# Grouped cross-attention with split float32r matmuls, then a gated FFN

A Trainium2 kernel in raw Bass, and a series of changes to it. Each change is traced through the code, then its result is given.

A preamble projects the context and the normalised input into keys and values for G groups, each operand split into a float32r high part and a remainder (`HI`, `LO`), and parks them in `k_park` and `v_park`. The main loop then runs groups, quads of four heads and batches: PE makes scores, value products and the output projection, ScalarE the exponentials and high parts, VectorE the row maxima, 32 by 32 transposes, reciprocals and remainders, and GpSimd further remainders. SP issues the printed transfers, among them the round trips of probabilities through `p_park` and of softmax reciprocals through `r_park`, with scores running `LEAD` steps ahead. The attention buffers in `att` take the SBUF space that the preamble buffers in `pre` gave up. Explicit semaphores order the work across engines; many are opened at 1, so that `steps(g, qd, t + 1)` stands for a step's own increment, and the last quad is interleaved with the layer norm, router and FFN.

## The inputs

The reference program's inputs, by name, type and shape:

~~~text
x: float32 [8, 128, 512]
ctx_4096: float32 [8, 128, 512]
L0_xattn_Wq: float32 [512, 4096]
L0_xattn_Wk: float32 [512, 512]
L0_xattn_Wv: float32 [512, 512]
L0_xattn_Wo: float32 [4096, 512]
L0_ffn_weight: float32 [512, 512]
L0_ffn_bias: float32 [512]
L0_ffn_gate_w: float32 [8, 512]
L0_ffn_in_channel_scale: float32 [8, 512]
L0_ffn_out_channel_scale: float32 [8, 512]
~~~

## The kernel

This version passes the check below. Parts that the changes do not touch are left out, as marked.

~~~python
import concourse.bass as bass
from concourse import mybir
from contextlib import ExitStack
HI, LO = 0, 1
TERMS = ((HI, HI), (HI, LO), (LO, HI))
def xattn_ffn(nc, x, ctx, wq, wk, wv, wo, ffn_w, ffn_b, gate_w, in_cs, out_cs, out):
    fp32 = mybir.dt.float32
    f32r = mybir.dt.float32r
    ALU = mybir.AluOpType
    ACT = mybir.ActivationFunctionType
    AX = mybir.AxisListType
    P = 128
    B, T, D = x.shape
    HC = D // P
    HEADS = wq.shape[1] // P
    G = wk.shape[1] // P
    QH = 4
    QUADS = HEADS // G // QH
    KEYS = 2 * T
    KC = KEYS // P
    E = gate_w.shape[0]
    HALF = 4
    NHALF = B // HALF
    UNITS = NHALF * QH
    PRE_UNITS = 2 * B + 2 * G * NHALF
    SCALE = float(P) ** -0.5
    EPS = 1e-5
    OS = 4
    LEAD = 3
    NB = KEYS // 32
    QB = P // 32
    es = ExitStack()
    with es:
        def sb(stack, name, shape, dt=fp32):
            return stack.enter_context(nc.sbuf_tensor(name, shape, dt))
        def sem(name):
            return es.enter_context(nc.semaphore(name))
        k_park = nc.dram_tensor("k_park", (G, P, B, 2, KEYS), fp32).ap()
        v_park = nc.dram_tensor("v_park", (G, P, B, 2, KC, P), fp32).ap()
        p_park = nc.dram_tensor("p_park", (4, QB, P, KC * QH * 32), fp32).ap()
        r_park = nc.dram_tensor("r_park", (4, P * QH), fp32).ap()
        xT = sb(es, "xT", [P, 2, HC, B * T], f32r)
        acc = sb(es, "acc", [P, B, D])
        wq_pair = sb(es, "wq_pair", [P, 2, HC, QH * P], f32r)
        raw_a = sb(es, "raw_a", [P, HC, D])
        raw_b = sb(es, "raw_b", [P, QH, D])
        ident = sb(es, "ident", [P, P])
        y = sb(es, "y", [P, 2, D])
        stats = sb(es, "stats", [P, 2, 6])
        mv = sb(es, "mv", [P, 2 * B, 2])
        vare = sb(es, "vare", [P, 2 * B])
        rstd0 = sb(es, "rstd0", [P, 2 * B])
        nwt = sb(es, "nwt", [P, 2 * B])
        nwt3 = sb(es, "nwt3", [P, 2 * B])
        rstd = sb(es, "rstd", [P, 2 * B])
        neg_half = sb(es, "neg_half", [P, 1])
        gate_raw = sb(es, "gate_raw", [P, D])
        scales = sb(es, "scales", [P, 2, D], f32r)
        nmax = sb(es, "nmax", [P, 2, 2])
        esum = sb(es, "esum", [P, 2, QH])
        rsum = sb(es, "rsum", [P, 2, QH])
        bias_b = sb(es, "bias_b", [P, D])
        gateT = sb(es, "gateT", [P, HC, E])
        with ExitStack() as pre:
            cT = sb(pre, "cT", [P, 2, HC, B * T], f32r)
            wv_pair = sb(pre, "wv_pair", [P, 2, HC, D], f32r)
            craw = sb(pre, "craw", [P, B, D])
            wk_pair = sb(pre, "wk_pair", [P, 2, HC, D], f32r)
            v_stage = sb(pre, "v_stage", [P, 2, G, 2, KC, P], f32r)
            k_stage = sb(pre, "k_stage", [P, 2, HALF, 2, QB, KC, 32], f32r)
        with ExitStack() as att:
            kg = sb(att, "kg", [P, B, 2, KEYS], f32r)
            qT = sb(att, "qT", [P, 2, QH, B * T], f32r)
            wo_pair = sb(att, "wo_pair", [P, 2, QH, D], f32r)
            vg = sb(att, "vg", [P, B, 2, KC, P], f32r)
            prob = sb(att, "prob", [P, 2, 2, KEYS])
            p_turned = sb(att, "p_turned", [P, 2, NB, QH, 32])
            p_high = sb(att, "p_high", [P, QB, KC, QH * 32], f32r)
            r_all = sb(att, "r_all", [P, 2, P, QH])
            p_low = sb(att, "p_low", [P, 2, QB, KC, QH * 32], f32r)
            oT = sb(att, "oT", [P, 2, QH, T], f32r)
            gmin = sb(att, "gmin", [P, 1])
            gbias = sb(att, "gbias", [P, 1])
            gfac = sb(att, "gfac", [P, B])
            gexp = sb(att, "gexp", [P, E])
            gsum = sb(att, "gsum", [P, 1])
            grec = sb(att, "grec", [P, 1])
            route3 = sb(att, "route3", [P, P])
# ... lines 89 to 94 left out
        bank = [es.enter_context(nc.psum_tensor(f"bank{i}", [P, 512], fp32)) for i in range(8)]
# ... lines 96 to 113 left out
        scales_hi, scales_ready, route3_zeroed = (
            sem("scales_hi"), sem("scales_ready"), sem("route3_zeroed"))
        wv_hi, wv_lo, wk_hi, wk_lo, wq_hi, wq_lo, wo_hi, wo_lo = (
            sem(n) for n in ("wv_hi", "wv_lo", "wk_hi", "wk_lo", "wq_hi", "wq_lo", "wo_hi", "wo_lo"))
        stats_ready, mv_ready, rstd_ready, rstd_step, y_ready = (
            sem(n) for n in ("stats_ready", "mv_ready", "rstd_ready", "rstd_step", "y_ready"))
        xt_ready, xt_hi, xt_lo, ct_ready, ct_hi, ct_lo = (
            sem(n) for n in ("xt_ready", "xt_hi", "xt_lo", "ct_ready", "ct_hi", "ct_lo"))
        proj_ready, proj_hi, proj_lo = sem("proj_ready"), sem("proj_hi"), sem("proj_lo")
        s_ready, max_ready, exp_ready, turned, p_parked, p_in, r_parked, r_in = (
            [sem(f"{n}{p}") for p in range(2)]
            for n in ("s_ready", "max_ready", "exp_ready", "turned", "p_parked", "p_in", "r_parked",
                      "r_in"))
        rsum_ready, o_scaled = sem("rsum_ready"), sem("o_scaled")
        p_hi, p_lo, av_ready, o_hi, o_lo, wo_ready, wo_free, acc_ready = (
            sem(n) for n in ("p_hi", "p_lo", "av_ready", "o_hi", "o_lo", "wo_ready", "wo_free",
                             "acc_ready"))
        sgn_step, sgn_ready, sgnt_ready, sgnt_copied, gatet_ready, gatet_copied = (
            sem(n) for n in ("sgn_step", "sgn_ready", "sgnt_ready", "sgnt_copied", "gatet_ready",
                             "gatet_copied"))
        yt_ready, yt_copied, logit_ready, gmin_ready, gbias_ready, gexp_ready, route_ready = (
            sem(n) for n in ("yt_ready", "yt_copied", "logit_ready", "gmin_ready", "gbias_ready",
                             "gexp_ready", "route_ready"))
# ... lines 137 to 146 left out
        def count(g, per_quad, qd, k):
            return g * (QUADS * per_quad) + (per_quad * qd + k)
        def quad_after(g, qd, k):
            return (g, qd + k) if qd + k < QUADS else (g + 1, qd + k - QUADS)
        def step_after(g, qd, t, k):
            return (g, qd, t + k) if t + k < B else (*quad_after(g, qd, 1), t + k - B)
        def pairs(g, qd, t):
            return g * (QUADS * B // 2) + (B // 2 * qd + t // 2 + 1)
        def head_cols(h):
            return slice(h * P, (h + 1) * P)
        def steps(g, qd, k):
            return g * (QUADS * B) + (B * qd + k + 1)
        def open_loop(engine, *semaphores):
            for s in semaphores:
                engine.sem_inc(s, 1)
        @block.sync
        def _(sp):
            wq_v = wq.rearrange("(c p) n -> p c n", p=P)
            wo_v = wo.rearrange("(h p) n -> p h n", p=P)
            def words(pair):
                return pair.bitcast(fp32)
            def load_x(b):
                sp.dma_start(acc[:, b, :], x[b]).then_inc(x_in[b], 16)
            def load_c(b):
                sp.dma_start(craw[:, b, :], ctx[b]).then_inc(c_in[b], 16)
            def load_wq(g, quad, c):
                cols = bass.ds(g * (QUADS * QH * P) + quad * QH * P, QH * P)
                sp.dma_start(raw_a[:, c, :], wq_v[:, c, cols]).then_inc(wq_in, 16)
            def load_wo(g, quad, h):
                head = bass.ds(g * (QUADS * QH) + quad * QH + h, 1)
                sp.dma_start(raw_b[:, h, :], wo_v[:, head, :].rearrange("p a n -> p (a n)")
                             ).then_inc(wo_in, 16)
            def load_k(g, b):
                sp.dma_start(words(kg[:, b, :, :]), k_park[g, :, b, :, :]).then_inc(k_in[b], 16)
            def load_v(g, b):
                sp.dma_start(words(vg[:, b, :, :, :]), v_park[g, :, b, :, :, :]).then_inc(v_in[b], 16)
            load_c(0)
# ... lines 184 to 196 left out
            for b in range(B):
                sp.wait_ge(proj_lo, 2 * b + 2)
                sp.dma_start(v_park[:, :, b].rearrange("g p s c k -> p g (s c k)"),
                             words(v_stage[:, b % 2]).rearrange("p g s c k -> p g (s c k)")
                             ).then_inc(v_parked[b % 2], 16)
                if b == 3:
                    sp.wait_ge(wv_lo, HC)
# ... lines 204 to 209 left out
            for part, src in enumerate((in_cs, out_cs)):
                for r in range(3):
                    sp.dma_start(y[32 * r:32 * r + E, part, :], src).then_inc(scales_in, 16)
            for u in range(G * NHALF):
                g, half = divmod(u, NHALF)
                sp.wait_ge(proj_lo, 2 * B + 2 * u + 2)
                sp.dma_start(k_park[g, :, half * HALF:(half + 1) * HALF].rearrange(
                    "p b s k -> p (b s k)"), words(k_stage[:, u % 2]).rearrange("p b s j c k -> p (b s j c k)")
                    ).then_inc(k_parked[u % 2], 16)
            sp.wait_ge(wq_lo, HC)
            for c in range(HC):
                load_wq(0, 1, c)
            for i in range(2):
                sp.wait_ge(v_parked[i], 16 * (B // 2))
                sp.wait_ge(k_parked[i], 16 * (G * NHALF // 2))
            sp.wait_ge(proj_ready, PRE_UNITS)
            def park_p(g, qd, t):
                for p in range(2):
                    sp.wait_ge(turned[p], steps(g, qd, t + 1))
                sp.dma_start(p_park[t % 4].rearrange("i (r j) e -> (i r) (j e)", j=QB),
                             p_turned[:, t % 2].rearrange("p k h q -> p (k h q)")
                             ).then_inc(p_parked[t % 2], 16)
                sp.wait_ge(rsum_ready, steps(g, qd, t + 1))
                sp.dma_start(r_park[t % 4].rearrange("(q h) -> q h", h=QH), rsum[:, t % 2]
                             ).then_inc(r_parked[t % 2], 16)
            def fetch_p(g, qd, t, first=False):
                sp.wait_ge(p_parked[t % 2], 16 * pairs(g, qd, t))
                if not first:
                    sp.wait_ge(av_ready, steps(g, qd, t - 1))
                sp.dma_start(words(p_low[:, t % 2]).rearrange("p i c q -> p i (c q)"),
                             p_park[t % 4].rearrange("i p e -> p i e")).then_inc(p_in[t % 2], 16)
            def fetch_r(g, qd, t, first=False):
                sp.wait_ge(r_parked[t % 2], 16 * pairs(g, qd, t))
                if not first:
                    sp.wait_ge(o_scaled, steps(g, qd, t - 2))
                sp.dma_start(r_all[:, t % 2].rearrange("p q h -> p (q h)"),
                             r_park[t % 4].rearrange("(a n) -> a n", a=1).broadcast_to((P, P * QH))
                             ).then_inc(r_in[t % 2], 16)
            for b in range(LEAD):
                load_k(0, b)
            for b in range(LEAD):
                load_v(0, b)
            park_p(0, 0, 0)
            fetch_p(0, 0, 0, first=True)
            fetch_r(0, 0, 0, first=True)
            park_p(0, 0, 1)
            load_k(0, LEAD)
            load_v(0, LEAD)
            fetch_p(0, 0, 1, first=True)
            def step(g, qd, t, last):
                final = last and qd == QUADS - 1
                first = g == 0 and qd == 0 and t == 0
                if not first and not (final and t + 1 >= B):
                    fetch_p(*step_after(g, qd, t, 1))
                if not (final and t + LEAD - 1 >= B):
                    park_p(*step_after(g, qd, t, LEAD - 1))
                if not (final and t + 1 >= B):
                    fetch_r(*step_after(g, qd, t, 1), first)
                if not final:
                    for h in {1: (0, 1), 5: (2,), 6: (3,)}.get(t, ()):
                        sp.wait_ge(wo_lo, count(g, QH, qd, QH))
                        load_wo(*quad_after(g, qd, 1), h)
                    ng, nqd = quad_after(g, qd, 1)
                    for c in {2: (0, 1), 3: (2,), 4: (3,)}.get(t, ()):
                        sp.wait_ge(wq_lo, count(ng, QH, nqd, QH))
                        if last:
                            sp.dma_start(raw_a[:, c, :], ffn_w[c * P:(c + 1) * P, :]).then_inc(ffn_in[c], 16)
                        else:
                            load_wq(*quad_after(g, qd, 2), c)
                if qd == QUADS - 1 and not last:
                    for p in range(2):
                        sp.wait_ge(s_ready[p], steps(g, qd, t + 1))
                    sp.wait_ge(av_ready, steps(g, qd, t + 1))
                    load_k(g + 1, t)
                    load_v(g + 1, t)
                if g == 0 and qd == 0 and LEAD + 1 + t < B:
                    load_k(0, LEAD + 1 + t)
                    load_v(0, LEAD + 1 + t)
            def group(g, last):
                for qd in range(QUADS):
                    for t in range(B):
                        step(g, qd, t, last)
            for g in range(G):
                group(g, g == G - 1)
            for b in range(B - 1):
                sp.wait_ge(out_ready, b + 1)
                sp.dma_start(out[b], acc[:, b, :]).then_inc(out_stored, 16)
            for i in range(2):
                cols = slice(i * (D // 2), (i + 1) * (D // 2))
                sp.wait_ge(half_out, i + 1)
                sp.dma_start(out[B - 1][:, cols], acc[:, B - 1, cols]).then_inc(out_stored, 16)
            sp.wait_ge(out_stored, 16 * (B + 1))
        @block.gpsimd
        def _(pool):
            open_loop(pool, p_lo)
            pool.memset(ident[:, :], 0.0).then_inc(zeroed, 1)
            pool.memset(neg_half[:, :], -0.5).then_inc(const_ready, 1)
            pool.memset(scales[:, :, :].bitcast(fp32), 0.0).then_inc(zeroed, 1)
            pool.wait_ge(zeroed, 1)
            pool.affine_select(out=ident[:, :], in_=ident[:, :], compare_op=ALU.not_equal, fill=1.0,
                               base=0, pattern=[[-1, P]], channel_multiplier=1
                               ).then_inc(const_ready, 1)
            def split_lo(pair, raw, c, hi_sem, hi_count, lo_sem):
                pool.wait_ge(hi_sem, hi_count)
                nc.gpsimd.tensor_tensor(pair[:, LO, c, :], raw[:, c, :], pair[:, HI, c, :],
                                        ALU.subtract).then_inc(lo_sem, 1)
            def make_rstd(i):
                sign = 1.0 if i < B else -1.0
                col = slice(i, i + 1)
                pool.wait_ge(mv_ready, i + 1)
                nc.gpsimd.tensor_scalar(vare[:, col], mv[:, i, 1:2], EPS, None, ALU.add
                                        ).then_inc(rstd_step, 1)
                pool.wait_ge(rstd_step, 3 * i + 1)
                nc.gpsimd.tensor_tensor(rstd0[:, col], vare[:, col], neg_half[:, :], ALU.pow
                                        ).then_inc(rstd_step, 1)
                pool.wait_ge(rstd_step, 3 * i + 2)
                nc.gpsimd.tensor_scalar(nwt[:, col], rstd0[:, col], rstd0[:, col], vare[:, col],
                                        ALU.mult, ALU.mult).then_inc(rstd_step, 1)
                pool.wait_ge(rstd_step, 3 * i + 3)
                nc.gpsimd.tensor_scalar(nwt3[:, col], nwt[:, col], -0.5 * sign, 1.5 * sign, ALU.mult,
                                        ALU.add).then_inc(rstd_ready, 1)
                pool.wait_ge(rstd_ready, 2 * i + 1)
                nc.gpsimd.tensor_tensor(rstd[:, col], rstd0[:, col], nwt3[:, col], ALU.mult
                                        ).then_inc(rstd_ready, 1)
            pool.wait_ge(const_ready, 2)
            for b in range(B):
                make_rstd(b)
# ... lines 337 to 340 left out
            def bias_add(b):
                pool.wait_ge(y_ready, B + b + 1)
                nc.gpsimd.tensor_tensor(acc[:, b], acc[:, b], bias_b[:, :], ALU.add
                                        ).then_inc(bias_added, 1)
            def ffn_add(b):
                pool.wait_ge(scaled_ready, b + 1)
                pool.wait_ge(bias_added, b + 1)
                nc.gpsimd.tensor_tensor(acc[:, b], acc[:, b], oscale[:, b % OS], ALU.add
                                        ).then_inc(out_ready, 1)
            def p_rest(g, qd, t):
                pool.wait_ge(p_hi, steps(g, qd, t + 1))
                part = p_low[:, t % 2].rearrange("p i c q -> p (i c q)")
                nc.gpsimd.tensor_tensor(part, part.bitcast(fp32),
                                        p_high[:, :].rearrange("p i c q -> p (i c q)"),
                                        ALU.subtract).then_inc(p_lo, 1)
            def wq_rest(g, qd, h):
                cols = head_cols(h)
                pool.wait_ge(wq_hi, count(g, QH, qd, h + 1))
                nc.gpsimd.tensor_tensor(wq_pair[:, LO, :, cols], raw_a[:, :, cols],
                                        wq_pair[:, HI, :, cols], ALU.subtract).then_inc(wq_lo, 1)
            def wo_rest(g, qd, h):
                pool.wait_ge(wo_hi, count(g, QH, qd, h + 1))
                nc.gpsimd.tensor_tensor(wo_pair[:, LO, h, :], raw_b[:, h, :], wo_pair[:, HI, h, :],
                                        ALU.subtract).then_inc(wo_lo, 1)
            def sgn(c):
                pool.wait_ge(ffn_in[c], 16)
                if c == 0:
                    pool.wait_ge(scales_ready, 1)
                else:
                    pool.wait_ge(sgn_ready, c)
                nc.gpsimd.tensor_scalar(y[:, 0], raw_a[:, c], 0.0, None, ALU.is_lt
                                        ).then_inc(sgn_step, 1)
                pool.wait_ge(sgn_step, 2 * c + 1)
                nc.gpsimd.tensor_scalar(raw_a[:, c], raw_a[:, c], 0.0, None, ALU.is_gt
                                        ).then_inc(sgn_step, 1)
                pool.wait_ge(sgn_step, 2 * c + 2)
                nc.gpsimd.tensor_tensor(raw_a[:, c], raw_a[:, c], y[:, 0], ALU.subtract
                                        ).then_inc(sgn_ready, 1)
            def step(g, qd, t, last):
                if t == 0:
                    for h in range(QH):
                        wo_rest(g, qd, h)
                p_rest(*step_after(g, qd, t, 1))
                if t >= B - 3 and not last:
                    wq_rest(*quad_after(g, qd, 2), t - (B - 3))
                if t == 1 and not (last and qd == QUADS - 1):
                    wq_rest(*quad_after(g, qd, 1), 3)
                if last and qd == QUADS - 2 and 3 <= t < 3 + HC:
                    sgn(t - 3)
            def final_step(t):
                g, qd = G - 1, QUADS - 1
                if t + 1 < B:
                    p_rest(g, qd, t + 1)
                make_rstd(B + t - 1)
                if t >= 2:
                    bias_add(t - 2)
                if t >= 4:
                    ffn_add(t - 4)
            def group(g, last):
                for qd in range(QUADS):
                    for t in range(B):
                        if last and qd == QUADS - 1 and t > 0:
                            final_step(t)
                        else:
                            step(g, qd, t, last)
# ... lines 406 to 409 left out
            for g in range(G - 1):
                group(g, False)
            pool.memset(route3[:, :], 0.0).then_inc(route3_zeroed, 1)
            pool.wait_ge(bias_in, 16)
            group(G - 1, True)
            make_rstd(2 * B - 1)
            pool.wait_ge(route_ready, B - 1)
            ffn_add(B - 4)
            bias_add(B - 2)
            ffn_add(B - 3)
            pool.wait_ge(route_ready, B)
            bias_add(B - 1)
            ffn_add(B - 2)
        @block.scalar
        def _(act):
            open_loop(act, *exp_ready, p_hi, o_hi)
            def copy(dst, src):
                return nc.scalar.activation(dst, src, ACT.Copy)
            def split_hi(pair, raw, c, sem_):
                copy(pair[:, HI, c, :], raw[:, c, :]).then_inc(sem_, 1)
            def xt_half(b):
                act.wait_ge(xt_ready, b + 1)
                copy(xT[:, HI, :, b * T:(b + 1) * T],
                     t_bank[0][:, :].rearrange("p (c t) -> p c t", c=HC)).then_inc(xt_hi, 1)
            def ct_half(b):
                act.wait_ge(ct_ready, b + 1)
                copy(cT[:, HI, :, b * T:(b + 1) * T],
                     t_bank[1][:, :].rearrange("p (c t) -> p c t", c=HC)).then_inc(ct_hi, 1)
# ... lines 438 to 443 left out
            for b in range(B):
                if b >= 2:
                    act.wait_ge(v_parked[b % 2], 16 * (b // 2))
                for kc in range(KC):
                    n = 2 * b + kc
                    if b + 1 < B:
                        (ct_half, xt_half)[kc](b + 1)
                    act.wait_ge(proj_ready, n + 1)
                    copy(v_stage[:, b % 2, :, HI, kc, :],
                         proj_bank[n % 2][:, :].rearrange("p (g d) -> p g d", g=G)
# ... lines 454 to 464 left out
            for u in range(G * NHALF):
                if 3 <= u < 6:
                    if u == 3:
                        act.wait_ge(scales_in, 96)
                        act.wait_ge(zeroed, 2)
                    rows = slice(32 * (u - 3), 32 * (u - 3) + E)
                    copy(scales[rows], y[rows]).then_inc(scales_hi, 1)
                if u >= 2:
                    act.wait_ge(k_parked[u % 2], 16 * (u // 2))
                for kc in range(KC):
                    n = 2 * B + 2 * u + kc
                    act.wait_ge(proj_ready, n + 1)
                    copy(k_stage[:, u % 2, :, HI, :, kc, :],
                         proj_bank[n % 2][:, :].rearrange("p (b r j) -> p b j r", b=HALF, j=QB)
                         ).then_inc(proj_hi, 1)
            for i in range(2):
                act.wait_ge(v_parked[i], 16 * (B // 2))
            def q_half(g, qd, u, first=False):
                half, h = divmod(u, QH)
                act.wait_ge(proj_ready, count(g, UNITS, qd, PRE_UNITS + u + 1))
                if not first:
                    act.wait_ge(s_ready[h // 2], steps(g, qd, HALF * (half + 1) - B))
                nc.scalar.activation(qT[:, HI, h, half * 512:(half + 1) * 512],
                                     proj_bank[u % 2][:, :], ACT.Copy, scale=SCALE
                                     ).then_inc(proj_hi, 1)
            def exps(g, qd, t, p, first=False):
                act.wait_ge(max_ready[p], steps(g, qd, t + 1))
                act.wait_ge(turned[p], steps(g, qd, t))
                if not first:
                    act.wait_ge(rsum_ready, steps(g, qd, t - 1))
                for j in range(2):
                    h = 2 * p + j
# ... lines 497 to 500 left out
            def p_half(g, qd, t, first=False):
                act.wait_ge(p_in[t % 2], 16 * pairs(g, qd, t))
                if not first:
                    act.wait_ge(av_ready, steps(g, qd, t))
# ... lines 505 to 526 left out
            def sgn_copy(c):
                act.wait_ge(sgnt_ready, c + 1)
                copy(sgnT[:, c, :], proj_bank[c % 2][:, :]).then_inc(sgnt_copied, 1)
            def routet_copy(b):
                act.wait_ge(routet_ready, b + 1)
                act.wait_ge(oscale_ready, b)
                copy(routeT[:, :], router_bank[b][:, 0:T]).then_inc(routet_copied, 1)
            def oscale_copy(b):
                act.wait_ge(oscale_ready, b + 1)
                if b >= OS:
                    act.wait_ge(out_ready, b - OS + 1)
                act.wait_ge(gfac_ready, b + 1)
                nc.scalar.activation(oscale[:, b % OS], oscale_bank[b][:, :], ACT.Copy,
                                     scale=gfac[:, b:b + 1]).then_inc(oscale_copied, 1)
            def z_half(b):
                act.wait_ge(z_ready, b + 1)
                if b >= 2:
                    act.wait_ge(ffn_ready, b - 1)
                copy(z_pair[:, b % 2, HI], router_bank[b][:, :].rearrange("p (c t) -> p c t", c=HC)
                     ).then_inc(z_hi, 1)
            def yt_copy(b):
                act.wait_ge(yt_ready, b + 1)
                if b >= 2:
                    act.wait_ge(z_ready, b - 1)
                    act.wait_ge(logit_ready, b - 1)
                copy(yT[:, b % 2], router_bank[b][:, :].rearrange("p (c t) -> p c t", c=HC)
                     ).then_inc(yt_copied, 1)
            def gate_exp(b):
                act.wait_ge(gbias_ready, b + 1)
                if b >= 1:
                    act.wait_ge(gsum_ready, b)
                nc.scalar.activation(gexp[:, :], router_bank[b][:, 0:E], ACT.Exp, bias=gbias[:, :],
                                     scale=rstd[:, B + b:B + b + 1]).then_inc(gexp_ready, 1)
            def step(g, qd, t, last):
                final, ahead = last and qd == QUADS - 1, step_after(g, qd, t, LEAD)
                if t == 0:
                    wo_half(g, qd, 0)
                    wo_half(g, qd, 1)
                    wo_half(g, qd, 2)
                o_half(g, qd, t)
                if t == 0:
                    wo_half(g, qd, 3)
                exps(*ahead, 0)
                p_half(*step_after(g, qd, t, 1))
                if t >= B - 3 and not last:
                    wq_half(*quad_after(g, qd, 2), t - (B - 3))
                if t == 1 and not final:
                    wq_half(*quad_after(g, qd, 1), 3)
                if not final:
                    q_half(*quad_after(g, qd, 1), t)
                exps(*ahead, 1)
                if final:
                    sgn_copy(0)
                    sgn_copy(1)
# ... lines 581 to 589 left out
            def final_step(t):
                g, qd = G - 1, QUADS - 1
                if t >= 3:
                    z_half(t - 3)
                    oscale_copy(t - 3)
                ffn_norm(t - 1)
                o_half(g, qd, t)
                if t >= 2:
                    gate_exp(t - 2)
                if t + LEAD < B:
                    exps(g, qd, t + LEAD, 0)
                if t == 1:
                    sgn_copy(2)
                    sgn_copy(3)
                if t + 1 < B:
                    p_half(g, qd, t + 1)
                if t + LEAD < B:
                    exps(g, qd, t + LEAD, 1)
                if t >= 2:
                    routet_copy(t - 2)
                yt_copy(t - 1)
            def group(g, last):
                for qd in range(QUADS):
                    for t in range(B):
                        if last and qd == QUADS - 1 and t > 0:
                            final_step(t)
                        else:
                            step(g, qd, t, last)
# ... lines 618 to 630 left out
            for g in range(G - 1):
                group(g, False)
            group(G - 1, True)
            z_half(B - 3)
            ffn_norm(B - 1)
            gate_exp(B - 2)
            oscale_copy(B - 3)
            yt_copy(B - 1)
            routet_copy(B - 2)
            z_half(B - 2)
            gate_exp(B - 1)
            oscale_copy(B - 2)
            routet_copy(B - 1)
            z_half(B - 1)
            oscale_copy(B - 1)
        @block.vector
        def _(dve):
            open_loop(dve, *max_ready, rsum_ready, *turned, o_lo, acc_ready)
            def subtract(dst, a, b):
                return nc.vector.tensor_tensor(dst, a, b, ALU.subtract)
            def layer_stats(i, b):
                nc.vector.bn_stats(stats[:, i % 2], acc[:, b, :]).then_inc(stats_ready, 1)
                dve.wait_ge(stats_ready, i + 1)
                nc.vector.bn_aggr(mv[:, i], stats[:, i % 2]).then_inc(mv_ready, 1)
            def layer_norm(i, b):
                dve.wait_ge(rstd_ready, 2 * i + 2)
                nc.vector.tensor_scalar(y[:, i % 2], acc[:, b, :], mv[:, i, 0:1], rstd[:, i:i + 1],
                                        ALU.subtract, ALU.mult).then_inc(y_ready, 1)
            def xt_rest(b):
                dve.wait_ge(xt_hi, b + 1)
                part = xT[:, :, :, b * T:(b + 1) * T]
                subtract(part[:, LO], t_bank[0][:, :].rearrange("p (c t) -> p c t", c=HC),
                         part[:, HI]).then_inc(xt_lo, 1)
            def ct_rest(b):
                dve.wait_ge(ct_hi, b + 1)
                part = cT[:, :, :, b * T:(b + 1) * T]
                subtract(part[:, LO], t_bank[1][:, :].rearrange("p (c t) -> p c t", c=HC),
                         part[:, HI]).then_inc(ct_lo, 1)
            ct_rest(0)
            dve.wait_ge(x_in[0], 16)
            layer_stats(0, 0)
            for c in range(HC):
                if c == 2:
                    dve.wait_ge(x_in[1], 16)
                    layer_stats(1, 1)
                    layer_norm(0, 0)
                dve.wait_ge(wv_hi, c + 1)
                subtract(wv_pair[:, LO, c, :], raw_a[:, c, :], wv_pair[:, HI, c, :]
                         ).then_inc(wv_lo, 1)
            xt_rest(0)
            layer_norm(1, 1)
            for b in range(B):
                for kc in range(KC):
                    n = 2 * b + kc
                    if b + 1 < B:
                        (ct_rest, xt_rest)[kc](b + 1)
                    if b + 2 < B:
                        if kc == 0:
                            dve.wait_ge(x_in[b + 2], 16)
                            layer_stats(b + 2, b + 2)
                        else:
# ... lines 692 to 707 left out
            def q_rest(g, qd, u):
                half, h = divmod(u, QH)
                dve.wait_ge(proj_hi, count(g, UNITS, qd, PRE_UNITS + u + 1))
                cols = slice(half * 512, (half + 1) * 512)
                nc.vector.scalar_tensor_tensor(qT[:, LO, h, cols], proj_bank[u % 2][:, :], SCALE,
                                               qT[:, HI, h, cols], ALU.mult, ALU.subtract
                                               ).then_inc(proj_lo, 1)
            def row_max(g, qd, t, p):
                dve.wait_ge(s_ready[p], steps(g, qd, t + 1))
                nc.vector.tensor_reduce(nmax[:, p], s_bank[p][:, :].rearrange(
                    "p (h k) -> p h k", h=2), AX.X, ALU.max, negate=True).then_inc(max_ready[p], 1)
            def row_recip(g, qd, t, first=False):
                for p in range(2):
                    dve.wait_ge(exp_ready[p], steps(g, qd, t + 1))
                if not first:
                    dve.wait_ge(r_parked[t % 2], 16 * pairs(g, qd, t) - 16)
                nc.vector.reciprocal(rsum[:, t % 2], esum[:, t % 2]).then_inc(rsum_ready, 1)
            def turn(g, qd, t, p, first=False):
                dve.wait_ge(exp_ready[p], steps(g, qd, t + 1))
                if not first:
                    dve.wait_ge(p_parked[t % 2], 16 * pairs(g, qd, t) - 16)
                nc.vector.transpose(
                    p_turned[:, t % 2, :, 2 * p:2 * p + 2, :].rearrange("p k h q -> p h k q"),
                    prob[:, p].rearrange("p h (k e) -> p h k e", e=32)).then_inc(turned[p], 1)
            def accumulate(g, qd, t):
                dve.wait_ge(wo_ready, steps(g, qd, t + 1))
                nc.vector.tensor_tensor(acc[:, t], wo_bank[:, :], acc[:, t], ALU.add
                                        ).then_inc(acc_ready, 1)
            def o_scale(g, qd, t):
                dve.wait_ge(av_ready, steps(g, qd, t + 1))
                dve.wait_ge(r_in[t % 2], 16 * pairs(g, qd, t))
                o = av_bank[:, :].rearrange("p (i h q) -> p i h q", i=QB, h=QH)
                nc.vector.tensor_tensor(o, o, r_all[:, t % 2].rearrange("p (i q) h -> p i h q", i=QB),
                                        ALU.mult).then_inc(o_scaled, 1)
            def o_rest(g, qd, t):
                dve.wait_ge(o_hi, steps(g, qd, t + 1))
                subtract(oT[:, LO].rearrange("p h (i q) -> p h i q", i=QB),
                         av_bank[:, :].rearrange("p (i h q) -> p h i q", i=QB, h=QH),
                         oT[:, HI].rearrange("p h (i q) -> p h i q", i=QB)).then_inc(o_lo, 1)
            def ffn_stats(b):
                dve.wait_ge(acc_ready, steps(G - 1, QUADS - 1, b + 1))
                layer_stats(B + b, b)
            def z_make(b):
# ... lines 751 to 759 left out
            def gate_max(b):
# ... lines 761 to 767 left out
                nc.vector.tensor_scalar(gbias[:, :], gmin[:, :], rstd[:, B + b:B + b + 1], -1.0, ALU.mult,
                                        ALU.mult).then_inc(gbias_ready, 1)
            def gate_route(b):
                dve.wait_ge(gexp_ready, b + 1)
# ... lines 772 to 774 left out
                nc.vector.tensor_scalar(blocks[:, 0:2, 0:E],
                                        gexp[:, :].unsqueeze(1).to_broadcast([P, 2, E]),
                                        1.0, None, ALU.mult).then_inc(route_hi, 1)
                dve.wait_ge(route_hi, b + 1)
                subtract(blocks[:, 2, 0:E], gexp[:, :], blocks[:, 0, 0:E]).then_inc(route_ready, 1)
            def gate_factor(b):
                nc.vector.tensor_reduce(gsum[:, :], gexp[:, :], AX.X, ALU.add).then_inc(gsum_ready, 1)
                dve.wait_ge(gsum_ready, b + 1)
                nc.vector.reciprocal(grec[:, :], gsum[:, :]).then_inc(grec_ready, 1)
                dve.wait_ge(grec_ready, b + 1)
                nc.vector.tensor_scalar(gfac[:, b:b + 1], grec[:, :], grec[:, :],
# ... lines 786 to 803 left out
            def step(g, qd, t, last):
                final, ahead = last and qd == QUADS - 1, step_after(g, qd, t, LEAD)
                o_scale(g, qd, t)
                row_max(*ahead, 0)
                o_rest(g, qd, t)
                turn(*ahead, 0)
                row_max(*ahead, 1)
                if not final:
                    q_rest(*quad_after(g, qd, 1), t)
                turn(*ahead, 1)
                row_recip(*ahead)
                if not final:
                    accumulate(g, qd, t)
            def final_step(t):
                g, qd = G - 1, QUADS - 1
                accumulate(g, qd, t - 1)
                if t >= 3:
                    z_make(t - 3)
                ffn_stats(t - 1)
                o_scale(g, qd, t)
                if t >= 2:
                    gate_max(t - 2)
                if t >= 3:
                    z_rest(t - 3)
                o_rest(g, qd, t)
                if t + LEAD < B:
                    row_max(g, qd, t + LEAD, 0)
                if t >= 2:
                    gate_route(t - 2)
                if t + LEAD < B:
                    row_max(g, qd, t + LEAD, 1)
                    turn(g, qd, t + LEAD, 0)
                if t >= 2:
                    gate_factor(t - 2)
                if t >= 3:
                    ffn_scale(t - 3)
                if t + LEAD < B:
                    turn(g, qd, t + LEAD, 1)
                    row_recip(g, qd, t + LEAD)
            def group(g, last):
                for qd in range(QUADS):
                    if last and qd == QUADS - 1:
                        dve.wait_ge(route3_zeroed, 1)
                    for t in range(B):
                        if last and qd == QUADS - 1 and t > 0:
                            final_step(t)
                        else:
                            step(g, qd, t, last)
            for u in range(QH):
                q_rest(0, 0, u)
            for t in range(LEAD):
                row_max(0, 0, t, 0)
                row_max(0, 0, t, 1)
                turn(0, 0, t, 0, first=t < 2)
                turn(0, 0, t, 1, first=t < 2)
                row_recip(0, 0, t, first=t < 2)
                q_rest(0, 0, QH + t)
            q_rest(0, 0, QH + LEAD)
# ... lines 862 to 883 left out
        def _(pe):
# ... lines 885 to 905 left out
            def ct_transpose(b):
                pe.wait_ge(c_in[b], 16)
                pe.wait_ge(ct_lo, b)
                for c in range(HC):
                    last = nc.tensor.transpose(t_bank[1][:, c * T:(c + 1) * T],
                                               craw[:, b, c * P:(c + 1) * P], ident[:, :])
                last.then_inc(ct_ready, 1)
            pe.wait_ge(const_ready, 2)
            ct_transpose(0)
            for b in range(B):
                for kc, (src, lo_sem) in enumerate(((cT, ct_lo), (xT, xt_lo))):
# ... lines 917 to 923 left out
                    product(proj_bank[n % 2][:, :],
# ... lines 925 to 928 left out
                            if n == 0 else {}
                            ).then_inc(proj_ready, 1)
                    if b + 1 < B:
                        (ct_transpose, xt_transpose)[kc](b + 1)
# ... lines 933 to 1073 left out
            def step(g, qd, t, last):
                final, ahead = last and qd == QUADS - 1, step_after(g, qd, t, LEAD)
                attend(g, qd, t)
                scores(*ahead, 0)
                if not final:
                    q_unit(*quad_after(g, qd, 1), t)
                scores(*ahead, 1)
                if final:
                    sgn_transpose(0)
                    sgn_transpose(1)
                project_out(g, qd, t, (0, 1, 2, 3))
            def final_step(t):
                g, qd = G - 1, QUADS - 1
                attend(g, qd, t)
                if t >= 2:
                    logits(t - 2)
                if t + LEAD < B:
                    scores(g, qd, t + LEAD, 0)
                    scores(g, qd, t + LEAD, 1)
                if t == 1:
                    sgn_transpose(2)
                    sgn_transpose(3)
                if t >= 3:
                    ffn_product(t - 3)
                project_out(g, qd, t, (0, 1))
                if t >= 2:
                    route_transpose(t - 2)
                y_transpose(t - 1)
                project_out(g, qd, t, (2, 3))
                if t >= 2:
                    channel_scales(t - 2)
            def group(g, last):
                for qd in range(QUADS):
                    for t in range(B):
                        if last and qd == QUADS - 1 and t > 0:
                            final_step(t)
                        else:
                            step(g, qd, t, last)
# ... lines 1112 to 1135 left out
_INS = ["x", "ctx_4096", "L0_xattn_Wq", "L0_xattn_Wk", "L0_xattn_Wv", "L0_xattn_Wo", "L0_ffn_weight",
        "L0_ffn_bias", "L0_ffn_gate_w", "L0_ffn_in_channel_scale", "L0_ffn_out_channel_scale"]
def kernel(**inputs):
# ... lines 1139 to 1143 left out
    for name in _INS:
        a = np.ascontiguousarray(inputs[name])
        arrays[f"in_{name}"] = a
        args.append(nc.dram_tensor(f"in_{name}", a.shape, mybir.dt.from_np(a.dtype),
                                   kind="ExternalInput").ap())
    args.append(nc.dram_tensor("out_y", arrays["in_x"].shape, mybir.dt.float32,
# ... lines 1150 to 1154 left out
~~~

## The check

Each version is built for the chip and then run in the instruction-level simulator with its race detector on. The run must end, and the outputs must be finite and agree with the reference within bounds. A version can fail by a data race (a PSUM bank conflict among them), a semaphore race, a deadlock, NaN or inf, wrong values, a read of memory that it has not written, or a refusal by the build. The simulator fills memory that was never written with NaN and refuses most reads of bytes that still belong to an earlier tile.

## Change 1, to the kernel above

~~~diff
--- before.py
+++ after.py
@@ -120,6 +120,7 @@
         xt_ready, xt_hi, xt_lo, ct_ready, ct_hi, ct_lo = (
             sem(n) for n in ("xt_ready", "xt_hi", "xt_lo", "ct_ready", "ct_hi", "ct_lo"))
         proj_ready, proj_hi, proj_lo = sem("proj_ready"), sem("proj_hi"), sem("proj_lo")
+        first_hi, first_lo = sem("first_hi"), sem("first_lo")
         s_ready, max_ready, exp_ready, turned, p_parked, p_in, r_parked, r_in = (
             [sem(f"{n}{p}") for p in range(2)]
             for n in ("s_ready", "max_ready", "exp_ready", "turned", "p_parked", "p_in", "r_parked",
@@ -216,6 +217,19 @@
                 sp.dma_start(k_park[g, :, half * HALF:(half + 1) * HALF].rearrange(
                     "p b s k -> p (b s k)"), words(k_stage[:, u % 2]).rearrange("p b s j c k -> p (b s j c k)")
                     ).then_inc(k_parked[u % 2], 16)
+                if u == 2:
+                    sp.wait_ge(proj_ready, 2 * B)
+                    sp.wait_ge(ct_ready, B)
+                    for i in range(2):
+                        sp.wait_ge(v_parked[i], 16 * (B // 2))
+                if 2 <= u < 2 + NHALF:
+                    half = u - 2
+                    sp.wait_ge(k_parked[u % 2], 16)
+                    for b in range(half * HALF, (half + 1) * HALF):
+                        load_k(0, b)
+                elif 4 <= u < 6:
+                    for b in range((u - 4) * HALF, (u - 3) * HALF):
+                        load_v(0, b)
             sp.wait_ge(wq_lo, HC)
             for c in range(HC):
                 load_wq(0, 1, c)
@@ -245,10 +259,6 @@
                 sp.dma_start(r_all[:, t % 2].rearrange("p q h -> p (q h)"),
                              r_park[t % 4].rearrange("(a n) -> a n", a=1).broadcast_to((P, P * QH))
                              ).then_inc(r_in[t % 2], 16)
-            for b in range(LEAD):
-                load_k(0, b)
-            for b in range(LEAD):
-                load_v(0, b)
             park_p(0, 0, 0)
             fetch_p(0, 0, 0, first=True)
             fetch_r(0, 0, 0, first=True)
@@ -637,10 +647,10 @@
             oscale_copy(B - 3)
             yt_copy(B - 1)
             routet_copy(B - 2)
+            gate_exp(B - 1)
             z_half(B - 2)
-            gate_exp(B - 1)
+            routet_copy(B - 1)
             oscale_copy(B - 2)
-            routet_copy(B - 1)
             z_half(B - 1)
             oscale_copy(B - 1)
         @block.vector
@@ -670,13 +680,12 @@
             dve.wait_ge(x_in[0], 16)
             layer_stats(0, 0)
             for c in range(HC):
-                if c == 2:
-                    dve.wait_ge(x_in[1], 16)
-                    layer_stats(1, 1)
-                    layer_norm(0, 0)
                 dve.wait_ge(wv_hi, c + 1)
                 subtract(wv_pair[:, LO, c, :], raw_a[:, c, :], wv_pair[:, HI, c, :]
                          ).then_inc(wv_lo, 1)
+            layer_norm(0, 0)
+            dve.wait_ge(x_in[1], 16)
+            layer_stats(1, 1)
             xt_rest(0)
             layer_norm(1, 1)
             for b in range(B):
~~~

The change issues group 0's `load_k` and `load_v` for all batches inside the `k_park` loop, drops the `LEAD` loads, and reorders the scalar tail and the first `layer_norm`. Two things are to be checked: whether the bytes of `kg` and `vg` have no remaining preamble reader when these loads write them, and whether each `k_in[b]` and `v_in[b]` counts one load per group.

`cT` comes first in `pre` and `kg` first in `att`, both behind the same `es` tensors, so they start at the same byte. With D = 512, T = 128 and B = 8, `kg` is 16 KiB per partition, exactly `cT[:, HI]`, and `kg[:, 0]` covers `cT[:, HI, 0, 0:512]`.

`PRE_UNITS` is 32: 16 V units, then 16 K units, two for each `u`. The context half of the keys is made from `cT` and `wk_pair`. At `u == 2` SP has waited for `proj_lo` at 22, which covers K units up to `u` = 2, for `proj_ready` at only 16, and for `ct_ready` and finished parks. `load_k(0, 0)` then writes while the context units of later `u` are still to come; the one for `u` = 4 (group 2, half 0) reads those same columns. `sp.wait_ge(proj_ready, PRE_UNITS)` stands behind the load, so nothing orders the write after that read.

The counts hold a second fault: `load_k(0, LEAD)` and `load_k(0, LEAD + 1 + t)` remain, so `k_in[3]` to `k_in[7]` gain 32 in group 0. Those loads are issued after the preamble, so the overwritten `cT` is met first.

Verdict: it fails with a data race.

Result: the version failed with a data race.

~~~text
RaceCondition: Single-core race (core 0)
READ(cT) without proper synchronization with prior op WRITE(kg) that updates k_in0 to 16, but this READ only waited on k_in0 >= 0. The prior op is SDMA packets on HWDGE queue of SP (qSPDynamicHW) engines 0,1,2,3,4,5,6,7,8,9,10,11,12,13,14,15 (#48 on engine 0).
Prior Instruction I-119 :  SP DMACopy wait:S[k_parked0]>=16 out=[dt.float32@kg_set:[[4096, 128], [1, 512]]] in=[dt.float32@k_park_set:[[4096, 128], [1, 512]]] queue=qSPDynamicHW mode=Copy oob_is_err=True cce_op=AluOpType.bypass single_packet=False ant_dge_precooked=True  update:S[k_in0]+=16
[cut]
~~~

## Change 2, to the kernel above

~~~diff
--- before.py
+++ after.py
@@ -38,7 +38,7 @@
         k_park = nc.dram_tensor("k_park", (G, P, B, 2, KEYS), fp32).ap()
         v_park = nc.dram_tensor("v_park", (G, P, B, 2, KC, P), fp32).ap()
         p_park = nc.dram_tensor("p_park", (4, QB, P, KC * QH * 32), fp32).ap()
-        r_park = nc.dram_tensor("r_park", (4, P * QH), fp32).ap()
+        r_park = nc.dram_tensor("r_park", (4, QB, QH, 32), fp32).ap()
         xT = sb(es, "xT", [P, 2, HC, B * T], f32r)
         acc = sb(es, "acc", [P, B, D])
         wq_pair = sb(es, "wq_pair", [P, 2, HC, QH * P], f32r)
@@ -58,7 +58,8 @@
         scales = sb(es, "scales", [P, 2, D], f32r)
         nmax = sb(es, "nmax", [P, 2, 2])
         esum = sb(es, "esum", [P, 2, QH])
-        rsum = sb(es, "rsum", [P, 2, QH])
+        rsum = sb(es, "rsum", [P, 2, 32])
+        r_turned = sb(es, "r_turned", [P, 2, 32])
         bias_b = sb(es, "bias_b", [P, D])
         gateT = sb(es, "gateT", [P, HC, E])
         with ExitStack() as pre:
@@ -76,7 +77,7 @@
             prob = sb(att, "prob", [P, 2, 2, KEYS])
             p_turned = sb(att, "p_turned", [P, 2, NB, QH, 32])
             p_high = sb(att, "p_high", [P, QB, KC, QH * 32], f32r)
-            r_all = sb(att, "r_all", [P, 2, P, QH])
+            r_all = sb(att, "r_all", [P, 2, P * QH])
             p_low = sb(att, "p_low", [P, 2, QB, KC, QH * 32], f32r)
             oT = sb(att, "oT", [P, 2, QH, T], f32r)
             gmin = sb(att, "gmin", [P, 1])
@@ -124,7 +125,7 @@
             [sem(f"{n}{p}") for p in range(2)]
             for n in ("s_ready", "max_ready", "exp_ready", "turned", "p_parked", "p_in", "r_parked",
                       "r_in"))
-        rsum_ready, o_scaled = sem("rsum_ready"), sem("o_scaled")
+        rsum_ready, r_ready, o_scaled = sem("rsum_ready"), sem("r_ready"), sem("o_scaled")
         p_hi, p_lo, av_ready, o_hi, o_lo, wo_ready, wo_free, acc_ready = (
             sem(n) for n in ("p_hi", "p_lo", "av_ready", "o_hi", "o_lo", "wo_ready", "wo_free",
                              "acc_ready"))
@@ -229,9 +230,10 @@
                 sp.dma_start(p_park[t % 4].rearrange("i (r j) e -> (i r) (j e)", j=QB),
                              p_turned[:, t % 2].rearrange("p k h q -> p (k h q)")
                              ).then_inc(p_parked[t % 2], 16)
-                sp.wait_ge(rsum_ready, steps(g, qd, t + 1))
-                sp.dma_start(r_park[t % 4].rearrange("(q h) -> q h", h=QH), rsum[:, t % 2]
-                             ).then_inc(r_parked[t % 2], 16)
+                sp.wait_ge(r_ready, steps(g, qd, t + 1))
+                for i in range(QB):
+                    sp.dma_start(r_park[t % 4, i], r_turned[32 * i:32 * i + QH, t % 2]
+                                 ).then_inc(r_parked[t % 2], 16)
             def fetch_p(g, qd, t, first=False):
                 sp.wait_ge(p_parked[t % 2], 16 * pairs(g, qd, t))
                 if not first:
@@ -239,11 +241,11 @@
                 sp.dma_start(words(p_low[:, t % 2]).rearrange("p i c q -> p i (c q)"),
                              p_park[t % 4].rearrange("i p e -> p i e")).then_inc(p_in[t % 2], 16)
             def fetch_r(g, qd, t, first=False):
-                sp.wait_ge(r_parked[t % 2], 16 * pairs(g, qd, t))
+                sp.wait_ge(r_parked[t % 2], 16 * QB * pairs(g, qd, t))
                 if not first:
                     sp.wait_ge(o_scaled, steps(g, qd, t - 2))
-                sp.dma_start(r_all[:, t % 2].rearrange("p q h -> p (q h)"),
-                             r_park[t % 4].rearrange("(a n) -> a n", a=1).broadcast_to((P, P * QH))
+                sp.dma_start(r_all[:, t % 2],
+                             r_park[t % 4].rearrange("(a i) h q -> a (i h q)", a=1).broadcast_to((P, P * QH))
                              ).then_inc(r_in[t % 2], 16)
             for b in range(LEAD):
                 load_k(0, b)
@@ -305,6 +307,7 @@
             pool.memset(ident[:, :], 0.0).then_inc(zeroed, 1)
             pool.memset(neg_half[:, :], -0.5).then_inc(const_ready, 1)
             pool.memset(scales[:, :, :].bitcast(fp32), 0.0).then_inc(zeroed, 1)
+            pool.memset(rsum[:, :, :], 0.0).then_inc(zeroed, 1)
             pool.wait_ge(zeroed, 1)
             pool.affine_select(out=ident[:, :], in_=ident[:, :], compare_op=ALU.not_equal, fill=1.0,
                                base=0, pattern=[[-1, P]], channel_multiplier=1
@@ -645,7 +648,7 @@
             oscale_copy(B - 1)
         @block.vector
         def _(dve):
-            open_loop(dve, *max_ready, rsum_ready, *turned, o_lo, acc_ready)
+            open_loop(dve, *max_ready, rsum_ready, r_ready, *turned, o_lo, acc_ready)
             def subtract(dst, a, b):
                 return nc.vector.tensor_tensor(dst, a, b, ALU.subtract)
             def layer_stats(i, b):
@@ -719,9 +722,11 @@
             def row_recip(g, qd, t, first=False):
                 for p in range(2):
                     dve.wait_ge(exp_ready[p], steps(g, qd, t + 1))
+                nc.vector.reciprocal(rsum[:, t % 2, 0:QH], esum[:, t % 2]).then_inc(rsum_ready, 1)
+                dve.wait_ge(rsum_ready, steps(g, qd, t + 1))
                 if not first:
-                    dve.wait_ge(r_parked[t % 2], 16 * pairs(g, qd, t) - 16)
-                nc.vector.reciprocal(rsum[:, t % 2], esum[:, t % 2]).then_inc(rsum_ready, 1)
+                    dve.wait_ge(r_parked[t % 2], 16 * QB * (pairs(g, qd, t) - 1))
+                nc.vector.transpose(r_turned[:, t % 2], rsum[:, t % 2]).then_inc(r_ready, 1)
             def turn(g, qd, t, p, first=False):
                 dve.wait_ge(exp_ready[p], steps(g, qd, t + 1))
                 if not first:
@@ -736,9 +741,8 @@
             def o_scale(g, qd, t):
                 dve.wait_ge(av_ready, steps(g, qd, t + 1))
                 dve.wait_ge(r_in[t % 2], 16 * pairs(g, qd, t))
-                o = av_bank[:, :].rearrange("p (i h q) -> p i h q", i=QB, h=QH)
-                nc.vector.tensor_tensor(o, o, r_all[:, t % 2].rearrange("p (i q) h -> p i h q", i=QB),
-                                        ALU.mult).then_inc(o_scaled, 1)
+                nc.vector.tensor_tensor(av_bank[:, :], av_bank[:, :], r_all[:, t % 2], ALU.mult
+                                        ).then_inc(o_scaled, 1)
             def o_rest(g, qd, t):
                 dve.wait_ge(o_hi, steps(g, qd, t + 1))
                 subtract(oT[:, LO].rearrange("p h (i q) -> p h i q", i=QB),
@@ -849,6 +853,7 @@
                             final_step(t)
                         else:
                             step(g, qd, t, last)
+            dve.wait_ge(zeroed, 3)
             for u in range(QH):
                 q_rest(0, 0, u)
             for t in range(LEAD):
~~~

The change transposes padded `rsum` into `r_turned`, parks it head-major with four DMAs, and multiplies `av_bank` by a flat `r_all`. Two things are to be checked: whether the order of block, head and query in `r_park` matches the columns of `av_bank`, and whether each `reciprocal` into a slot of `rsum` is ordered after the `transpose` that last read it.

`transpose` works in 32 by 32 blocks, as the Trainium skill (VectorE: DVE Perf Modes) states, so row `32 * i + h` of `r_turned` holds head h of queries `32 * i` to `32 * i + 31`. Block i's DMA puts rows `32 * i` to `32 * i + 3` into `r_park[t % 4, i]`, so word `128 * i + 32 * h + q` is block i, head h, query q. `a (i h q)` broadcasts that order, and `o_rest` reads `av_bank` as `p (i h q)`: the same column. Columns 4 to 31 of `rsum` are zeroed, which `dve.wait_ge(zeroed, 3)` awaits.

After that zeroing, both users of `rsum` are on VectorE, whose queue is strict FIFO. The `transpose` of step t - 2 precedes the `reciprocal` of t - 1, whose completion VectorE awaits on `rsum_ready` before it reaches step t, so the old slot has been read. `r_ready` opens at 1 and step s brings it to s + 2, as `park_p` asks. Four parks give 64 counts per step, and `16 * QB * (pairs(g, qd, t) - 1)` covers the slot's earlier parks before `r_turned` is rewritten.

Verdict: it passes the check.

Result: the version passed the check.

## Change 3, on top of change 2

~~~diff
--- before.py
+++ after.py
@@ -648,7 +648,7 @@
             oscale_copy(B - 1)
         @block.vector
         def _(dve):
-            open_loop(dve, *max_ready, rsum_ready, r_ready, *turned, o_lo, acc_ready)
+            open_loop(dve, *max_ready, rsum_ready, *turned, o_lo, acc_ready)
             def subtract(dst, a, b):
                 return nc.vector.tensor_tensor(dst, a, b, ALU.subtract)
             def layer_stats(i, b):
~~~

The change takes `r_ready` out of the vector engine's `open_loop`, so that this semaphore starts at zero instead of one. Two things are to be checked: whether every `park_p` wait on `r_ready`, the last one included, asks for a count that the `row_recip` transposes reach, and whether those transposes can run without any transfer queued behind that wait.

Number the steps s = 0 to N - 1, with N = `G * QUADS * B`. `park_p` waits for `steps(g, qd, t + 1)`, which is s + 2. `row_recip` gives `r_ready` one count per step: three calls in the prologue, then one per step until `t + LEAD < B` fails in the last quad, N in all. From zero, step s brings the count to s + 1, so each park needs the next step's transpose, and the last park asks for N + 1.

Earlier parks get through. SP parks t + 2 in `step` t, and the transpose of t + 3 runs in VectorE's step t, needing, among other transfers, `fetch_r` of t, `fetch_p` of t + 1 (ScalarE runs `p_half` of t + 1 ahead of the second `exps`) and the park of t + 1, all issued before that wait.

In the last quad, SP's step B - 3 stops on `r_ready` in `park_p` of B - 1, with all N transposes done and nothing left to add a count. `fetch_r` of B - 2 is queued behind, so VectorE waits in `o_scale` for `r_in[0]`. `o_half` of B - 2 needs the `av_bank` that this `o_scale` would scale, so ScalarE stops there, ahead of `p_half` of B - 1. GpSimd then waits in `p_rest` of B - 1 for `p_hi`, and PE has no `oT` of B - 2 to project.

Verdict: it deadlocks.

Result: the version deadlocked.

~~~text
DeadlockException: Deadlock detected!
simulate(): machine quiescent with 22 timeline(s) still parked — deadlock:
  core 0 I-1261: parked on SemWait { wait: SyncWait { sync_type: semaphore, id: 195, ant_name: Some("r_ready"), wait_mode: sem_ge_imm, wait_value: Some(65), wait_reg: None }, receive_overhead_ns: 0 }
  core 0 I-1742: parked on SemWait { wait: SyncWait { sync_type: semaphore, id: 197, ant_name: Some("p_hi"), wait_mode: sem_ge_imm, wait_value: Some(65), wait_reg: None }, receive_overhead_ns: 35 }
  core 0 I-1744: parked on DeviceAcquire { device: Engine { engine: Pool, component: WAIT_STAGE }, role: OTHER, parts: DeviceParts { mask: 65535, mode: 0 } }
  core 0 I-1746: parked on DeviceAcquire { device: Engine { engine: Pool, component: WAIT_STAGE }, role: OTHER, parts: DeviceParts { mask: 65535, mode: 0 } }
[cut]
~~~
